# A change to a kernel

A Trainium2 kernel in raw Bass. Each change is traced through the code before it is run; then its result is given, and at the end why.

## The inputs

From the reference program:

~~~python
kernel_name = 'mk_adaln_d2_jaxref_r8_429ca6'
~~~

The reference program's inputs, by name, type and shape:

~~~text
L0_attn_x: float32 [32, 256, 128]
L0_attn_w_q: float32 [128, 128]
L0_attn_w_k: float32 [128, 128]
L0_attn_w_v: float32 [128, 128]
L0_attn_g_q: float32 [8]
L0_attn_g_k: float32 [8]
L0_attn_w_o: float32 [128, 128]
L0_attn_b_o: float32 [128]
L0_attn_gamma: float32 [128]
L0_attn_beta: float32 [128]
L0_ffn_controller: float32 [128, 32, 4]
L0_ffn_f1: float32 [128, 32, 4, 32]
L0_ffn_bias: float32 [32, 4, 32]
L0_ffn_f2: float32 [32, 4, 32, 128]
L0_c: float32 [32, 128]
L0_wmod: float32 [128, 768]
L1_attn_Wq: float32 [128, 128]
L1_attn_bq: float32 [128]
L1_attn_Wk: float32 [128, 128]
L1_attn_bk: float32 [128]
L1_attn_Wv: float32 [128, 128]
L1_attn_bv: float32 [128]
L1_attn_Wo: float32 [128, 128]
L1_attn_bo: float32 [128]
L1_ffn_w1_w: float32 [512, 128]
L1_ffn_w1_s: float32 [512]
L1_ffn_w2_w: float32 [512, 128]
L1_ffn_w2_s: float32 [512]
L1_ffn_h1_w: float32 [512, 512]
L1_ffn_h1_s: float32 [512]
L1_ffn_h2_w: float32 [512, 512]
L1_ffn_h2_s: float32 [512]
L1_ffn_w3_w: float32 [128, 512]
L1_ffn_w3_s: float32 [128]
L1_c: float32 [32, 128]
L1_wmod: float32 [128, 768]
~~~

## The kernel

This version passes the check below. Parts that the changes do not touch are left out, as marked.

~~~python
from contextlib import ExitStack
import numpy as np
import concourse.bass as bass
from concourse import mybir
F32 = mybir.dt.float32
F32R = mybir.dt.float32r
F16 = mybir.dt.float16
BF16 = mybir.dt.bfloat16
I32 = mybir.dt.int32
ALU = mybir.AluOpType
ACT = mybir.ActivationFunctionType
AX = mybir.AxisListType
P = 128
B = 32
T = 256
D = 128
TT = T // P
H = 16
HD = D // H
G = 4
MOD = 6 * D
LN_EPS = 1e-5
CHUNKS = 8
UNIT = 257
UNIT_PAD = 260
ROW_CA0, ROW_SA0, ROW_GA0, ROW_GABO0, ROW_CB0, ROW_SB0, ROW_GB0, ROW_GA1, ROW_GABO1 = range(9)
ROWS = 9
SA, CA, GA, SB, CB, GB = range(6)
# ... lines 29 to 34 stand in the diff
def bf16_parts(row):
# ... lines 36 to 40 left out
def wait(eng, sem, n):
    if isinstance(n, int) and n <= 0:
        return
    eng.wait_ge(sem, n)
# ... lines 45 to 55 left out
def score_bound(nc, ctx, dram, sbuf, psum):
    def sem(name):
        return dram["semaphores"].enter_context(nc.semaphore("s1_" + name))
    def sb(name, shape, dt=F32):
        return ctx.enter_context(nc.sbuf_tensor("s1_" + name, shape, dt))
    modcol, ident, wqk, bqk, small = (sbuf[k] for k in ("modcol", "ident", "wqk1", "bqk1", "small_scores"))
    squared, most, moved, step = map(sem, ("squared", "most", "moved", "step"))
# ... lines 63 to 100 left out
def setup_phase(nc, ctx, dram, sbuf, psum, attention):
# ... lines 102 to 125 left out
    with nc.Block() as block:
# ... lines 127 to 180 left out
        def _(dve):
# ... lines 182 to 189 left out
            def part(layer, which):
                return mod_ps[:, layer, which * D:(which + 1) * D]
            gates = ((0, GA), (0, GB), (1, GA))
# ... lines 193 to 228 left out
def attention_0(nc, ctx, dram, sbuf, psum, following):
# ... lines 230 to 234 left out
    def sb(name, shape, dt=F32):
        return ctx.enter_context(nc.sbuf_tensor("a0_" + name, shape, dt))
# ... lines 237 to 244 stand in the diff
    by_gate, wg = sb("by_gate", [P, 2, D]), sb("wg", [P, 2, H])
# ... lines 246 to 250 left out
    hT, xnT = [sb(f"hT{i}", [P, T]) for i in range(2)], sb("xnT", [P, T])
# ... lines 252 to 259 stand in the diff
    gT, oT = sb("gT", [P, T]), sb("oT", [P, T])
    unread, ones16 = sb("unread", [P, 1]), sb("ones16", [P, 2], F16)
    SC = [psum[:, 1024 * i:1024 * (i + 1)] for i in range(2)]
    PO = psum[:, 2048:2048 + UNIT]
# ... lines 264 to 270 stand in the diff
    scaled_done, h_done = sem("scaled"), sem("h")
# ... lines 272 to 278 stand in the diff
    scores_ready, probs_ready, heads_done = map(sem, ("scores_ready", "probs_ready", "heads_done"))
    gT_done, oT_done, wo_done, projected, x_biased, x_done = map(
        sem, ("gT", "oT", "wo_gated", "projected", "x_biased", "x_done"))
    vdiag = [bass.AP(tensor=v[:, :, :, :].tensor, offset=v[:, :, :, :].offset,
# ... lines 283 to 294 left out
    def there(b):
        return not isinstance(b, int) or 0 <= b < B
# ... lines 297 to 303 stand in the diff
        wait(sp, mod_norm_loaded, n * 16)
# ... lines 305 to 309 left out
    def rstd(pool, n, moments, vareps, out, moments_done, vareps_done, out_done, used):
        wait(pool, out_done, n)
        pool.wait_ge(moments_done, n + 1)
        nc.gpsimd.tensor_tensor(vareps[:, :], moments[:, :, 1], eps[:, 0:TT], ALU.add).then_inc(vareps_done, 1)
        pool.wait_ge(vareps_done, n + 1)
        wait(pool, used, n)
        nc.gpsimd.tensor_tensor(out[:, :], vareps[:, :], minus_half[:, 0:TT], ALU.pow).then_inc(out_done, 1)
    def modulate(pool, n, p):
# ... lines 318 to 320 left out
        nc.gpsimd.tensor_tensor(scaled[:, :, :], xhat[:, :, :],
                                mod_norm[p][:, 0:1, :].broadcast_to([P, TT, D]), ALU.mult).then_inc(scaled_done, 1)
        pool.wait_ge(scaled_done, n + 1)
        wait(pool, turned, n)
        nc.gpsimd.tensor_tensor(h[:, :, :], scaled[:, :, :],
                                mod_norm[p][:, 1:2, :].broadcast_to([P, TT, D]), ALU.add).then_inc(h_done, 1)
    def norm_1(pool, n):
        rstd(pool, n, moments1, vareps1, rstd1, moments1_done, vareps1_done, rstd1_done, xhat_done)
    def norm_2(pool, n):
        rstd(pool, n, moments2, vareps2, rstd2, moments2_done, vareps2_done, rstd2_done, xn_done)
# ... lines 331 to 346 left out
    def stats_1(dve, n):
# ... lines 348 to 354 left out
    def norm_1a(dve, n):
        moments_of(dve, n, stats1, moments1, stats1_done, moments1_done, xhat_done)
    def norm_1b(dve, n):
        wait(dve, scaled_done, n)
        standardise(dve, n, lambda t: tile(n, t)[:, 0, :], xhat, moments1, rstd1, rstd1_done, xhat_done)
# ... lines 360 to 370 left out
    def part(p, i):
        return stack[p][:, :, :, i, :].rearrange("p k h d -> p (k h) d")
    def normed():
        return qkn[:, :, :, :].rearrange("p k t (h d) -> p (k t h) d", d=HD)
    def run():
        with nc.Block() as block:
# ... lines 377 to 399 left out
            def _(pe):
# ... lines 401 to 407 stand in the diff
                    last.then_inc(turned, 1)
                def project_qk(n):
                    pe.wait_ge(xnT_done, n + 1)
                    wait(pe, qkn_done, n)
                    for t in range(TT):
# ... lines 413 to 420 stand in the diff
                                                    wg[:, :, :].rearrange("p k h -> p (k h)"), start=True, stop=True)
                    if there(b + 1):
                        for t in range(TT):
                            last = nc.tensor.matmul(PV[:, t * D:(t + 1) * D], hT[1 - p][:, t * P:(t + 1) * P], wv[:, :], start=True, stop=True)
# ... lines 425 to 432 stand in the diff
                                                       stack[p][:, 1, t * H + G * g:t * H + G * (g + 1), :, :].rearrange("p h s d -> p (h s d)"),
# ... lines 434 to 453 stand in the diff
                    if c == 0:
                        pe.wait_ge(kT_done, b + 1)
                        pe.wait_ge(qT_done, b + 1)
                    wait(pe, probs_ready, b * CHUNKS + (c - 1))
                    for kb in range(TT):
                        for r in range(2):
                            rows = slice(32 * (r0 + r), 32 * (r0 + r) + 32)
                            last = nc.tensor.matmul(SC[c % 2][:, (TT * r + kb) * T:(TT * r + kb + 1) * T],
                                                    kT[p][rows, g, kb * P:(kb + 1) * P], qT[p][rows, g, :], start=True, stop=True)
                    last.then_inc(scores_ready, 1)
                def heads(b, p, g):
                    if g == 0:
                        wait(pe, oT_done, b)
                        pe.wait_ge(values_done, b + 1)
                    pe.wait_ge(probs_ready, b * CHUNKS + (2 * g + 2))
# ... lines 469 to 481 stand in the diff
                    last.then_inc(projected, 1)
# ... lines 483 to 517 stand in the diff
                def square(n):
                    act.wait_ge(qk_psum, n + 1)
# ... lines 520 to 558 stand in the diff
                def gate_out(n, p):
                    pool.wait_ge(mod_gate_loaded[p], n * 8 + (16 - 8 * p))
                    wait(pool, projected, n - 1)
                    nc.gpsimd.tensor_tensor(wo_gated[p][:, :], wo[:, :], mod_gate[p][:, 0, :], ALU.mult).then_inc(wo_done, 1)
                    pool.wait_ge(xhat_done, n + 1)
                    nc.gpsimd.tensor_tensor(tiles(n), tiles(n), mod_gate[p][:, 1:2, :].broadcast_to([P, TT, D]),
                                            ALU.add).then_inc(x_biased, 1)
                def pair_up(dst, src):
                    return nc.gpsimd.tensor_tensor(dst, src, ones16[:, 0:1].unsqueeze(2).unsqueeze(3).broadcast_to([P, TT * H, 2, HD]), ALU.mult)
                def double_queries(n, p):
# ... lines 569 to 583 stand in the diff
                nc.gpsimd.memset(ones16[:, :], 1.0).then_inc(ones_set, 1)
                pool.wait_ge(ones_set, 1)
# ... lines 586 to 595 stand in the diff
                    wait(dve, newton, n * RSQRT_STEPS)
                    nc.vector.tensor_reduce(norm2[:, :], squares[:, :, :], AX.X, ALU.add).then_inc(norm2_done, 1)
                def newton_step(n, k):
                    if k == 1:
                        dve.wait_ge(norm2_done, n + 1)
                        ins = nc.vector.tensor_scalar(norm2c[:, :], norm2[:, :], NORM_FLOOR, (RSQRT_LEAD * SPLIT_SCALE) ** -2, ALU.max, ALU.mult)
# ... lines 602 to 621 left out
                    if k == 9:
                        wait(dve, gate_in_done, n)
# ... lines 624 to 626 left out
                def scale(n):
                    dve.wait_ge(newton, n * RSQRT_STEPS + RSQRT_STEPS)
                    wait(dve, lo_done, n)
                    nc.vector.tensor_tensor(qkn[:, :, :, :].rearrange("p k t (h d) -> p t k h d", d=HD),
# ... lines 631 to 641 stand in the diff
# ... lines 642 to 644 left out
                def logits_out(n):
                    dve.wait_ge(vl_psum, n + 1)
                    wait(dve, gate_in_done, n)
                    nc.vector.tensor_copy(logits[:, :], PL).then_inc(logits_done, 1)
# ... lines 649 to 655 stand in the diff
                                            rnorm[:, :].rearrange("p (a g r) -> p a r g", a=2 * TT, r=G), ALU.mult).then_inc(gate_in_done, 1)
                def values(n, p):
# ... lines 658 to 666 stand in the diff
                    nc.vector.tensor_copy(kT[p][:, :, :].rearrange("p g k -> p (g k)"), PT16).then_inc(kT_done, 1)
# ... lines 668 to 674 stand in the diff
                    wait(dve, projected, n)
                    nc.vector.scalar_tensor_tensor(out=oT[:, :], in0=PO[:, 0:T], scalar=PO[:, T:UNIT], in1=gT[:, :],
                                                   op0=ALU.add, op1=ALU.mult).then_inc(oT_done, 1)
# ... lines 678 to 713 stand in the diff
                    if ahead:
                        stats_2(dve, b + 3, 1)
# ... lines 716 to 736 stand in the diff
# ... lines 737 to 756 left out
CB_ = 8
# ... lines 758 to 763 left out
def experts_opening(nc, ctx, dram, sbuf):
    def sem(name):
        return dram["semaphores"].enter_context(nc.semaphore("e_" + name))
    def sb(name, shape, dt=F32):
        return ctx.enter_context(nc.sbuf_tensor("e_" + name, shape, dt))
    X, minus_half, eps = (sbuf[k] for k in ("X", "minus_half", "eps"))
# ... lines 770 to 817 left out
def experts_0(nc, ctx, dram, sbuf, psum, opening, following):
    def sem(name):
        return dram["semaphores"].enter_context(nc.semaphore("e_" + name))
    def sb(name, shape, dt=F32):
        return ctx.enter_context(nc.sbuf_tensor("e_" + name, shape, dt))
    X, ident, minus_half, eps = (sbuf[k] for k in ("X", "ident", "minus_half", "eps"))
    ctrl, f1, f2, bias, tie, first_row, piece0 = sbuf["experts"]
    gates = sb("gates", [P, CB_, D])
# ... lines 826 to 851 left out
    turned, turned_done, logits_psum, best_done, takenT_done = map(
        sem, ("turned", "turned_done", "logits_psum", "best", "takenT"))
    sent_done, inner_psum, inner_done, relued_done = map(sem, ("sent", "inner_psum", "inner", "relued"))
    given_psum, given_dve, given_act = map(sem, ("given_psum", "given_dve", "given_act"))
    turned_back, givenT_dve, givenT_act, out_psum, delta_done, x_done = map(
# ... lines 857 to 1056 left out
        def turned_out(eng, copy, done, m, q):
            wait(eng, turned_back, m * TB_ + (q + 1))
            wait(eng, out_psum, m * CB_ + (q // TT - 1))
            copy(givenT[q % 4][:, :, :].rearrange("p g d -> p (g d)"), B_TURN[q % 2]).then_inc(done, 1)
# ... lines 1061 to 1119 left out
            def residual(n):
                wait(pool, delta_done, n + 1)
                nc.gpsimd.tensor_tensor(tiles(n), tiles(n), delta[n % 2][:, :, :], ALU.add).then_inc(x_done, 1)
# ... lines 1123 to 1237 left out
    def sb(name, shape, dt=F32):
        if name not in sbuf["a1"]:
            sbuf["a1"][name] = ctx.enter_context(nc.sbuf_tensor("a1_" + name, shape, dt))
        return sbuf["a1"][name]
    X, ident, minus_half, eps, modcol = (sbuf[k] for k in ("X", "ident", "minus_half", "eps", "modcol"))
# ... lines 1243 to 1246 left out
    xhat, hT = sb("xhat", [P, TT, D]), [sb(f"hT{i}", [P, T]) for i in range(2)]
# ... lines 1248 to 1251 left out
    qT = [sb(f"qT{i}", [P, G, T], F32R) for i in range(2)]
    kT = [sb(f"kT{i}", [P, G, T], F32R) for i in range(2)]
    probs = sb("probs", [P, 4, 2, TT, T])
# ... lines 1255 to 1258 left out
    PT, PQ = psum[:, 2560:3072], psum[:, 3072:3584]
    PV = PT[:, T:2 * T]
# ... lines 1261 to 1263 left out
    turned, hT_done, qk_psum, qk_done, v_psum, values_done = map(sem, ("turned", "hT", "qk_psum", "qk", "v_psum", "values"))
    by_cos_done, rope_products, rope_done, hi_done, stacks_done = map(sem, ("by_cos", "rope_products", "rope", "hi", "stacks"))
    stacks_psum, even_out, odd_out = map(sem, ("stacks_psum", "even_out", "odd_out"))
    scores_ready, probs_ready, heads_done = map(sem, ("scores_ready", "probs_ready", "heads_done"))
    sums_done, sums_turned, recip_done, heads_tok_done = map(sem, ("sums", "sums_turned", "recip", "heads_tok"))
    heads_turned, oT_done, projected, delta_done, x_biased, x_done = map(
        sem, ("heads_turned", "oT", "projected", "delta", "x_biased", "x_done"))
    vdiag = [[bass.AP(tensor=v[:, :, :, :].tensor, offset=v[:, :, :, :].offset + 64 * s,
                      ap=[[TT * H * 32, P], [G * 32, TT * G], [32 + 16, 2], [1, HD]]) for s in range(2)] for v in vpad]
# ... lines 1273 to 1283 left out
    def is_last(b, back=0):
# ... lines 1285 to 1308 left out
        def turn(n):
            pe.wait_ge(xhat_done, n + 1)
            wait(pe, values_done, n - 1)
            for t in range(TT):
                last = nc.tensor.transpose(PT[:, t * P:(t + 1) * P], xhat[:, t, :], ident[:, :])
            last.then_inc(turned, 1)
        def project_qk(n, p):
            pe.wait_ge(hT_done, n + 1)
            wait(pe, odd_out, n * 2)
            for t in range(TT):
                last = nc.tensor.matmul(PQ[:, t * 2 * D:(t + 1) * 2 * D], hT[p][:, t * P:(t + 1) * P], wqk[:, :], start=True, stop=True)
            last.then_inc(qk_psum, 1)
# ... lines 1321 to 1401 left out
        def project_out(n):
            pe.wait_ge(oT_done, n + 1)
            for t in range(TT):
                last = nc.tensor.matmul(PP[:, T + t * D:T + (t + 1) * D], oT[:, t * P:(t + 1) * P], wo[:, :], start=True, stop=True)
            last.then_inc(projected, 1)
# ... lines 1407 to 1534 left out
        def turned_out(n, p):
            dve.wait_ge(turned, n + 1)
            wait(dve, qk_psum, n - 1)
            wait(dve, v_psum, n - 1)
            nc.vector.tensor_scalar(hT[p][:, :], PT[:, 0:T], mod(0, n), mod(1, n), ALU.mult, ALU.add).then_inc(hT_done, 1)
# ... lines 1540 to 1689 left out
    def sb(name, shape, dt=F32):
        sbuf["a1"][name] = ctx.enter_context(nc.sbuf_tensor("a1_" + name, shape, dt))
        return sbuf["a1"][name]
    X, ident, ident16, minus_half, eps, modcol = (sbuf[k] for k in ("X", "ident", "ident16", "minus_half", "eps", "modcol"))
    wqk, bqk, rope = (sbuf[k] for k in ("wqk1", "bqk1", "rope"))
    stats, moments, vareps, rstd = sb("stats", [P, TT, 6]), sb("moments", [P, TT, 2]), sb("vareps", [P, TT]), sb("rstd", [P, TT])
    xhat, hT = sb("xhat", [P, TT, D]), [sb("hT0", [P, T])]
# ... lines 1697 to 1701 left out
    PT, PQ = psum[:, 2560:3072], psum[:, 3072:3584]
    stats_done, moments_done, vareps_done, rstd_done, xhat_done = map(sem, ("stats", "moments", "vareps", "rstd", "xhat"))
    turned, hT_done, qk_psum, qk_done, v_psum, values_done = map(sem, ("turned", "hT", "qk_psum", "qk", "v_psum", "values"))
    by_cos_done, rope_products, rope_done, hi_done, stacks_done = map(sem, ("by_cos", "rope_products", "rope", "hi", "stacks"))
    kstack_psum, qstack_psum, kT_done, qT_done = map(sem, ("kstack_psum", "qstack_psum", "kT", "qT"))
# ... lines 1707 to 1712 left out
    def turn(pe, n):
        pe.wait_ge(xhat_done, n + 1)
        wait(pe, values_done, n - 1)
        wait(pe, qT_done, n - 1)
        for t in range(TT):
            last = nc.tensor.transpose(PT[:, t * P:(t + 1) * P], xhat[:, t, :], ident[:, :])
        last.then_inc(turned, 1)
    def project_qk(pe, n, p):
        pe.wait_ge(hT_done, n + 1)
        wait(pe, kT_done, n - 1)
        for t in range(TT):
            last = nc.tensor.matmul(PQ[:, t * 2 * D:(t + 1) * 2 * D], hT[p][:, t * P:(t + 1) * P], wqk[:, :], start=True, stop=True)
        last.then_inc(qk_psum, 1)
# ... lines 1726 to 1755 left out
    def turned_out(dve, n, p):
        dve.wait_ge(turned, n + 1)
        wait(dve, qk_psum, n - 1)
        wait(dve, v_psum, n - 1)
        nc.vector.tensor_scalar(hT[p][:, :], PT[:, 0:T], mod(0, n), mod(1, n), ALU.mult, ALU.add).then_inc(hT_done, 1)
# ... lines 1761 to 1800 left out
    def sb(name, shape, dt=F32):
        if name not in sbuf["a1"]:
            sbuf["a1"][name] = ctx.enter_context(nc.sbuf_tensor("a1_" + name, shape, dt))
        return sbuf["a1"][name]
    X, ident, ident16 = (sbuf[k] for k in ("X", "ident", "ident16"))
# ... lines 1806 to 1808 left out
    hT, qstack, kstack = opening["hT"], opening["qstack"], opening["kstack"]
# ... lines 1810 to 1812 left out
    qT = [sb(f"qT16_{i}", [P, G, T], F16) for i in range(2)]
    kT = [sb(f"kT16_{i}", [P, G, T], F16) for i in range(2)]
    probs = sb("probs", [P, 4, 2, TT, T])
# ... lines 1816 to 1818 left out
    PT, PQ = psum[:, 2560:3072], psum[:, 3072:3584]
    PV = PT[:, T:2 * T]
    PP = psum[:, 3584:4096]
    PT16, PQ16 = PT.bitcast(F16), PQ.bitcast(F16)
    mod_gate_loaded = [sem(f"mod_gate_loaded{i}") for i in range(2)]
    xhat_done, hT_done, qk_done, v_psum, values_done, stacks_done = map(sem, ("xhat", "hT", "qk", "v_psum", "values", "stacks"))
    zeroed, ones_done = map(sem, ("zeroed", "ones"))
    kstack_psum, qstack_psum, kT_done, qT_done = map(sem, ("kstack_psum", "qstack_psum", "kT", "qT"))
    scores_ready, probs_ready, heads_done = map(sem, ("scores_ready", "probs_ready", "heads_done"))
    sums_done, sums_turned, recip_done, heads_tok_done = map(sem, ("sums", "sums_turned", "recip", "heads_tok"))
    heads_turned, oT_done, wo_done, projected, x_biased, x_done = map(
        sem, ("heads_turned", "oT", "wo_gated", "projected", "x_biased", "x_done"))
    vdiag = [[bass.AP(tensor=v[:, :, :, :].tensor, offset=v[:, :, :, :].offset + 64 * s,
                      ap=[[TT * H * 32, P], [G * 32, TT * G], [32 + 16, 2], [1, HD]]) for s in range(2)] for v in vpad]
# ... lines 1833 to 1839 left out
    def there(b):
        return not isinstance(b, int) or 0 <= b < B
# ... lines 1842 to 1871 left out
        def turn_queries(n, p):
            pe.wait_ge(values_done, n + 1)
            for t in range(TT):
                for g in range(G):
                    src = qstack[p][:, t * H + G * g:t * H + G * (g + 1), :, :].rearrange("p h s d -> p (h s d)")
                    last = nc.tensor.transpose(PT16[:, g * T + t * P:g * T + (t + 1) * P], src, ident16[:, :])
            last.then_inc(qstack_psum, 1)
# ... lines 1879 to 1915 left out
        def project_out(n, p):
            pe.wait_ge(oT_done, n + 1)
            pe.wait_ge(wo_done, n + 1)
            for t in range(TT):
                last = nc.tensor.matmul(PP[:, T + t * D:T + (t + 1) * D], oT[:, t * P:(t + 1) * P], wo_gated[p][:, :], start=True, stop=True)
            last.then_inc(projected, 1)
# ... lines 1922 to 2031 left out
        def queries_out(n, p):
            dve.wait_ge(qstack_psum, n + 1)
            wait(dve, scores_ready, n * CHUNKS - CHUNKS)
            nc.vector.tensor_copy(qT[p][:, :, :].rearrange("p g k -> p (g k)"), PT16).then_inc(qT_done, 1)
# ... lines 2036 to 2048 left out
        def residual(n):
            dve.wait_ge(projected, n + 1)
            dve.wait_ge(x_biased, n + 1)
            nc.vector.tensor_tensor(tiles(n), tiles(n), PP[:, T:2 * T].rearrange("p (t d) -> p t d", t=TT), ALU.add).then_inc(x_done, 1)
# ... lines 2053 to 2121 left out
    def sb(name, shape, dt=F32):
        sbuf["ffn"][name] = ctx.enter_context(nc.sbuf_tensor("ffn_" + name, shape, dt))
        return sbuf["ffn"][name]
    X, ident, minus_half, eps, modcol = (sbuf[k] for k in ("X", "ident", "minus_half", "eps", "modcol"))
# ... lines 2126 to 2129 left out
    stats_done, moments_done, vareps_done, rstd_done, xhat_done, turned = map(
        sem, ("stats", "moments", "vareps", "rstd", "xhat", "turned"))
    full_done, hi_done, lo_done, psum_done = map(sem, ("full0", "hi0", "lo0", "psum0"))
# ... lines 2133 to 2167 left out
    def turn(pe, n):
        pe.wait_ge(xhat_done, n + 1)
        wait(pe, full_done, n)
        for t in range(FTT):
            last = nc.tensor.transpose(turned_psum[:, t * P:(t + 1) * P], xhat[:, t, :], ident[:, :])
        last.then_inc(turned, 1)
# ... lines 2174 to 2204 left out
def ffn_1(nc, ctx, dram, sbuf, psum, split, opening):
# ... lines 2206 to 2210 left out
    def sb(name, shape, dt=F32):
        if name not in sbuf["ffn"]:
            sbuf["ffn"][name] = ctx.enter_context(nc.sbuf_tensor("ffn_" + name, shape, dt))
        return sbuf["ffn"][name]
    X, ident = sbuf["X"], sbuf["ident"]
# ... lines 2216 to 2224 left out
    hi_done, lo_done = [sem(f"hi{i}") for i in range(4)], [sem(f"lo{i}") for i in range(4)]
# ... lines 2226 to 2228 left out
    y_done, turned_back, x_done = sem("y"), sem("turned_back"), sem("x_done")
# ... lines 2230 to 2245 left out
    def is_last(n, back=0):
# ... lines 2247 to 2277 left out
        def turn(n):
            wait(pe, x_done, n - 3)
            opening["turn"](pe, n)
# ... lines 2281 to 2332 left out
    def scalar(act):
# ... lines 2334 to 2341 left out
        def gelu(layer, n, m):
            act.wait_ge(psum_done[layer], n * KH + (m + 1))
            wait(act, psum_done[layer + 1], n * sums[layer + 1])
            nc.scalar.activation(full[layer + 1][:, m, :], bank[m % 2], ACT.Gelu,
                                 scale=scales[:, 1 + layer, m:m + 1]).then_inc(full_done[layer + 1], 1)
            if split:
                nc.scalar.activation(hi[layer + 1][:, m, :], bank[m % 2], ACT.Gelu,
                                     scale=scales[:, 1 + layer, m:m + 1]).then_inc(hi_done[layer + 1], 1)
# ... lines 2350 to 2396 left out
    def vector(dve):
# ... lines 2398 to 2416 left out
        def residual(n):
            dve.wait_ge(turned_back, n + 1)
            nc.vector.tensor_tensor(tiles(n), tiles(n), bank[6].rearrange("p (t d) -> p t d", t=FTT), ALU.add).then_inc(x_done, 1)
# ... lines 2420 to 2448 left out
def adaln_program(nc, ins, out):
    with ExitStack() as ctx:
        def sb(name, shape, dt=F32):
            return ctx.enter_context(nc.sbuf_tensor(name, shape, dt))
        psum_all = ctx.enter_context(nc.psum_tensor("psum_all", [P, 8 * 512], F32))
        psum = psum_all[:, :]
        X = sb("X", [P, B * TT, D])
# ... lines 2456 to 2462 stand in the diff
                        for lo in range(0, n, CHECK)]
# ... lines 2464 to 2466 left out
        dram = {
            "x": x_view, "table": table,
            "condT": [ins["c0T"], ins["c1T"]], "wmod": [ins["wmod0"], ins["wmod1"]],
            "bo": [ins["bo0"], ins["bo1"]], "check_pieces": check_pieces,
        }
        dram["semaphores"] = ctx
        dram["table_stored"] = ctx.enter_context(nc.semaphore("table_stored"))
        dram["first_x_loaded"] = [ctx.enter_context(nc.semaphore(f"first_x_loaded{n}")) for n in range(FIRST)]
# ... lines 2475 to 2481 stand in the diff
        dram["loads"] += [
# ... lines 2483 to 2494 left out
        with ExitStack() as layer:
            def sbe(name, shape, dt=F32):
                return layer.enter_context(nc.sbuf_tensor(name, shape, dt))
# ... lines 2498 to 2507 left out
            with ExitStack() as part:
# ... lines 2509 to 2515 stand in the diff
                    (sbuf["wqk0"][:, :], ins["wqk0"]), (sbuf["wv0"][:, :], ins["wv0"]), (sbuf["wo0"][:, :], ins["wo0"]),
# ... lines 2517 to 2520 left out
                dram["fills"] += [(v[:, :, :, :], 0.0) for v in sbuf["vpad"]]
# ... lines 2522 to 2528 left out
        with ExitStack() as layer:
            def sb2(name, shape, dt=F32):
                return layer.enter_context(nc.sbuf_tensor(name, shape, dt))
# ... lines 2532 to 2539 left out
            with ExitStack() as part:
                def sb1(name, shape, dt=F32):
                    return part.enter_context(nc.sbuf_tensor(name, shape, dt))
# ... lines 2543 to 2629 left out
~~~

## The check

Each version is built for the chip and then run in the instruction-level simulator with its race detector on. The run must end, and the outputs must be finite and agree with the reference within bounds. A version can fail by a data race, a semaphore race, a deadlock, NaN or inf, wrong values, a read of memory that it has not written, or a refusal by the build. The simulator fills memory that was never written with NaN and refuses most reads of bytes that still belong to an earlier tile. The race detector takes semaphore waits and drains, with what follows from them, as order. Queue order serves between TensorE's matmuls and transposes, except in the row-tile case below; on another engine it does not order a compute instruction's write after an earlier compute instruction's read, whatever the distance. It also counts as data races, when nothing orders them, two engines on one PSUM bank and 32-partition quadrant, reads included; two matmuls from different row tiles of one tiling mode into one bank and quadrant; and two Pool instructions in which different Q7 cores both read or both write the same 16 partitions, the cores being counted from each operand's start partition. A wait on an engine's compute instruction covers its earlier compute instructions. Most reads of SBUF or PSUM bytes last written under another tensor's name are refused, padding included.

## Change 1, to the kernel above

~~~diff
--- before.py
+++ after.py
@@ -29,6 +29,7 @@
 NORM_FLOOR = 1e-24
 SPLIT_SCALE = 64.0
 COLLAPSE, SHARPNESS = 0.27, 15.0
+GATE_MIDDLE, GATE_SPREAD = 0.625, 0.375
 RSQRT_MAGIC = float(0x5F3759DF)
 RSQRT_STEPS = 9
 RSQRT_LEAD = 0.375
@@ -237,8 +238,8 @@
     X, ident, ident16 = sbuf["X"], sbuf["ident"], sbuf["ident16"]
     vpad, probs = sbuf["vpad"], sbuf["probs"]
     wqk, wv, wo, gammacol, betacol, gqk = (sbuf[k] for k in ("wqk0", "wv0", "wo0", "gamma", "beta", "gqk"))
-    minus_half, eps, biases = sbuf["minus_half"], sbuf["eps"], sbuf["biases"]
-    tanh_bias, gate_k_bias, gate_q_bias = (biases[:, i:i + 1] for i in range(3))
+    minus_half, eps = sbuf["minus_half"], sbuf["eps"]
+    tanh_bias = -COLLAPSE * SHARPNESS
     mod_norm = [sb(f"mod_norm{i}", [P, 2, D]) for i in range(2)]
     mod_gate = [sb(f"mod_gate{i}", [P, 2, D]) for i in range(2)]
     wo_gated = [sb(f"wo_gated{i}", [P, D]) for i in range(2)]
@@ -252,8 +253,8 @@
     squares, qkn = sb("squares", [P, 64, HD]), sb("qkn", [P, 2, TT, D])
     norm2, norm2c, seed, rnorm = (sb(n, [P, 64]) for n in ("norm2", "norm2c", "seed", "rnorm"))
     nw = [sb(f"newton{i}", [P, 64]) for i in range(6)]
-    logits, gate_in, gate_tanh = sb("logits", [P, 64]), sb("gate_in", [P, 64]), sb("gate_tanh", [P, 2, TT, H])
-    gate_k, gate_q = sb("gate_k", [P, TT * H]), [sb(f"gate_q{i}", [P, TT, D]) for i in range(2)]
+    logits, gate_in, tanh_k = sb("logits", [P, 64]), sb("gate_in", [P, 64]), sb("tanh_k", [P, TT * H])
+    tanh_q = [sb(f"tanh_q{i}", [P, TT, D]) for i in range(2)]
     stack = [sb(f"stack{i}", [P, 2, TT * H, 4, HD], F16) for i in range(2)]
     qT = [sb(f"qT{i}", [P, G, T], F16) for i in range(2)]
     kT = [sb(f"kT{i}", [P, G, T], F16) for i in range(2)]
@@ -264,7 +265,7 @@
     PT, PQ = psum[:, 2560:3072], psum[:, 3072:3584]
     PV, PL = PT[:, 0:T], PT[:, T:T + 64]
     PG, PP = psum[:, 3584:3840], psum[:, 3840:4096]
-    PT16 = PT.bitcast(F16)
+    PT16, PG16 = PT.bitcast(F16), psum[:, 3584:4096].bitcast(F16)
     ones_set, x_loaded, mod_norm_loaded, wg_done = map(sem, ("ones_set", "x_loaded", "mod_norm_loaded", "wg"))
     mod_gate_loaded = [sem(f"mod_gate_loaded{i}") for i in range(2)]
     stats1_done, moments1_done, vareps1_done, rstd1_done, xhat_done = map(sem, ("stats1", "moments1", "vareps1", "rstd1", "xhat"))
@@ -272,7 +273,7 @@
     stats2_done, moments2_done, vareps2_done, rstd2_done, xn_done = map(sem, ("stats2", "moments2", "vareps2", "rstd2", "xn"))
     turned, hT_done, xnT_done, qk_psum, vl_psum = map(sem, ("turned", "hT", "xnT", "qk_psum", "vl_psum"))
     squares_done, norm2_done, newton, qkn_done, logits_done = map(sem, ("squares", "norm2", "newton", "qkn", "logits"))
-    gate_in_done, gate_tanh_done, gates_done, values_done = map(sem, ("gate_in", "gate_tanh", "gates", "values"))
+    gate_in_done, gates_done, values_done = map(sem, ("gate_in", "gates", "values"))
     hi_done, lo_done, key_stacked, query_stacked, qT_done, kT_done = map(
         sem, ("hi", "lo", "key_stacked", "query_stacked", "qT", "kT"))
     kstack_psum, qstack_psum, gates_psum = map(sem, ("kstack_psum", "qstack_psum", "gates_psum"))
@@ -297,7 +298,7 @@
     def up_to(n):
         return min(n, B) if isinstance(n, int) else n
     def every(eng, step):
-        for b in range(-3, B + 2):
+        for b in range(-3, B + 1):
             step(b, b % 2)
     def load(sp, n, p):
         wait(sp, h_done, n - 1)
@@ -401,7 +402,8 @@
                 def turn(n):
                     pe.wait_ge(h_done, n + 1)
                     pe.wait_ge(xn_done, n + 1)
-                    wait(pe, qT_done, n - 1)
+                    wait(pe, values_done, n - 1)
+                    wait(pe, logits_done, n)
                     for i, src in enumerate((h, xn)):
                         for t in range(TT):
                             last = nc.tensor.transpose(PT[:, (i * TT + t) * P:(i * TT + t + 1) * P], src[:, t, :], ident[:, :])
@@ -413,8 +415,8 @@
                         last = nc.tensor.matmul(PQ[:, t * 2 * D:(t + 1) * 2 * D], xnT[:, t * P:(t + 1) * P], wqk[:, :], start=True, stop=True)
                     last.then_inc(qk_psum, 1)
                 def project_logits_v(b, p):
-                    pe.wait_ge(hT_done, up_to(b + 3))
                     pe.wait_ge(xnT_done, up_to(b + 3))
+                    wait(pe, kT_done, up_to(b + 2))
                     if there(b + 2):
                         for t in range(TT):
                             last = nc.tensor.matmul(PL[:, t * 2 * H:(t + 1) * 2 * H], xnT[:, t * P:(t + 1) * P],
@@ -425,8 +427,7 @@
                     last.then_inc(vl_psum, 1)
                 def turn_keys(n, p):
                     pe.wait_ge(key_stacked, n + 1)
-                    pe.wait_ge(values_done, n + 1)
-                    pe.wait_ge(logits_done, up_to(n + 2))
+                    pe.wait_ge(xnT_done, up_to(n + 2))
                     for t in range(TT):
                         for g in range(G):
                             last = nc.tensor.transpose(PT16[:, g * T + t * P:g * T + (t + 1) * P],
@@ -434,20 +435,20 @@
                                                        ident16[:, :])
                     last.then_inc(kstack_psum, 1)
                 def turn_queries(n, p):
-                    pe.wait_ge(kT_done, n + 1)
                     pe.wait_ge(query_stacked, n + 1)
+                    wait(pe, x_done, n - 2)
+                    wait(pe, gT_done, n - 1)
                     for t in range(TT):
                         for g in range(G):
-                            last = nc.tensor.transpose(PT16[:, g * T + t * P:g * T + (t + 1) * P],
+                            last = nc.tensor.transpose(PG16[:, g * T + t * P:g * T + (t + 1) * P],
                                                        stack[p][:, 0, t * H + G * g:t * H + G * (g + 1), :, :].rearrange("p h s d -> p (h s d)"),
                                                        ident16[:, :])
                     last.then_inc(qstack_psum, 1)
                 def turn_gates(n, p):
                     pe.wait_ge(gates_done, n + 1)
-                    wait(pe, gT_done, n)
-                    wait(pe, x_done, n - 1)
+                    pe.wait_ge(qT_done, up_to(n + 2))
                     for t in range(TT):
-                        last = nc.tensor.transpose(PG[:, t * P:(t + 1) * P], gate_q[p][:, t, :], ident[:, :])
+                        last = nc.tensor.transpose(PG[:, t * P:(t + 1) * P], tanh_q[p][:, t, :], ident[:, :])
                     last.then_inc(gates_psum, 1)
                 def scores(b, p, c):
                     g, r0 = c // 2, c % 2 * 2
@@ -469,13 +470,12 @@
                     for kb in range(TT):
                         for r in range(G):
                             last = nc.tensor.matmul(PO[32 * r:32 * r + 32, :], vpad[p][:, kb, G * r + g, :],
-                                                    probs[:, (2 * g + r // 2) % 4, r % 2, kb, 0:UNIT],
+                                                    probs[:, 2 * g + r // 2, r % 2, kb, 0:UNIT],
                                                     start=(g == 0 and kb == 0), stop=(g == G - 1 and kb == TT - 1))
                     last.then_inc(heads_done, 1)
                 def project_out(n, p):
                     pe.wait_ge(oT_done, n + 1)
                     pe.wait_ge(wo_done, n + 1)
-                    pe.wait_ge(gT_done, up_to(n + 2))
                     wait(pe, x_done, n)
                     for t in range(TT):
                         last = nc.tensor.matmul(PP[:, t * D:(t + 1) * D], oT[:, t * P:(t + 1) * P], wo_gated[p][:, :], start=True, stop=True)
@@ -483,35 +483,40 @@
                 def step(b, p):
                     if isinstance(b, int) and b == -2:
                         pe.wait_ge(wg_done, 2)
-                    for pair in range(CHUNKS // 2):
-                        if there(b):
-                            scores(b, p, 2 * pair)
-                            scores(b, p, 2 * pair + 1)
-                        if pair == 0:
-                            if isinstance(b, int) and b == 0:
-                                turn(2)
-                            if there(b - 1):
-                                heads(b - 1, 1 - p, G - 1)
-                            if isinstance(b, int) and b == B:
-                                bound_sums(pe)
-                            if there(b + 2):
-                                project_qk(b + 2)
-                            if there(b + 2) or there(b + 1):
-                                project_logits_v(b, p)
-                        elif there(b):
-                            heads(b, p, pair - 1)
-                        if pair == 1 and there(b + 1):
-                            turn_keys(b + 1, 1 - p)
-                        if pair == 2:
-                            if there(b + 1):
-                                turn_queries(b + 1, 1 - p)
-                            if there(b):
-                                turn_gates(b, p)
-                        if pair == 3:
-                            if there(b - 1):
-                                project_out(b - 1, 1 - p)
-                            if there(b + 3) and not (isinstance(b, int) and b == -1):
-                                turn(b + 3)
+                    if there(b):
+                        scores(b, p, 0)
+                        scores(b, p, 1)
+                    if b == 0:
+                        turn(2)
+                    if there(b + 2):
+                        project_qk(b + 2)
+                    if there(b + 1):
+                        turn_keys(b + 1, 1 - p)
+                        turn_queries(b + 1, 1 - p)
+                    if there(b):
+                        scores(b, p, 2)
+                        scores(b, p, 3)
+                    if there(b - 1):
+                        heads(b - 1, 1 - p, 2)
+                        heads(b - 1, 1 - p, 3)
+                    if b == B:
+                        bound_sums(pe)
+                    if there(b):
+                        scores(b, p, 4)
+                        scores(b, p, 5)
+                    if there(b + 2) or there(b + 1):
+                        project_logits_v(b, p)
+                    if there(b):
+                        turn_gates(b, p)
+                    if there(b - 1):
+                        project_out(b - 1, 1 - p)
+                    if there(b + 3) and b != -1:
+                        turn(b + 3)
+                    if there(b):
+                        scores(b, p, 6)
+                        scores(b, p, 7)
+                        heads(b, p, 0)
+                        heads(b, p, 1)
                 every(pe, step)
             @block.scalar
             def _(act):
@@ -520,39 +525,50 @@
                     wait(act, norm2_done, n)
                     nc.scalar.activation(squares[:, :, :].rearrange("p a d -> p (a d)"), PQ, ACT.Square).then_inc(squares_done, 1)
                 def gate(n, p):
+                    by_kind = gate_in[:, :].rearrange("p (t k v) -> p t k v", t=TT, k=2)
                     act.wait_ge(gate_in_done, n + 1)
-                    wait(act, gates_done, n)
-                    nc.scalar.activation(gate_tanh[:, :, :, :].rearrange("p k t v -> p t k v"),
-                                         gate_in[:, :].rearrange("p (t k v) -> p t k v", t=TT, k=2),
-                                         ACT.Tanh, scale=0.5 / SPLIT_SCALE).then_inc(gate_tanh_done, 1)
                     wait(act, gates_psum, n - 1)
+                    nc.scalar.activation(tanh_q[p][:, :, :].rearrange("p t (v d) -> p t v d", d=HD),
+                                         by_kind[:, :, 0, :].unsqueeze(3).broadcast_to([P, TT, H, HD]), ACT.Tanh, scale=0.5 / SPLIT_SCALE)
                     wait(act, values_done, n)
-                    act.wait_ge(gate_tanh_done, n + 1)
-                    nc.scalar.activation(gate_k[:, :], gate_tanh[:, 1, :, :].rearrange("p t v -> p (t v)"), ACT.Identity,
-                                         bias=gate_k_bias, scale=0.375)
-                    nc.scalar.activation(gate_q[p][:, :, :].rearrange("p t (v d) -> p (t v) d", d=HD),
-                                         gate_tanh[:, 0, :, :].rearrange("p t v -> p (t v)").unsqueeze(2).broadcast_to([P, TT * H, HD]),
-                                         ACT.Identity, bias=gate_q_bias, scale=0.1875).then_inc(gates_done, 1)
+                    nc.scalar.activation(tanh_k[:, :].rearrange("p (t v) -> p t v", t=TT), by_kind[:, :, 1, :],
+                                         ACT.Tanh, scale=0.5 / SPLIT_SCALE).then_inc(gates_done, 1)
                 def gT_out(n):
                     act.wait_ge(gates_psum, n + 1)
+                    wait(act, projected, n)
                     wait(act, oT_done, n)
-                    nc.scalar.copy(gT[:, :], PG).then_inc(gT_done, 1)
+                    nc.scalar.activation(gT[:, :], PG, ACT.Identity, bias=GATE_MIDDLE * GATE_SPREAD / 2,
+                                         scale=GATE_SPREAD ** 2 / 2).then_inc(gT_done, 1)
+                def hT_out(n, p):
+                    act.wait_ge(turned, n + 1)
+                    wait(act, vl_psum, n)
+                    nc.scalar.copy(hT[p][:, :], PT[:, 0:T]).then_inc(hT_done, 1)
+                def split_high(n, p):
+                    act.wait_ge(qkn_done, n + 1)
+                    wait(act, kstack_psum, n - 1)
+                    wait(act, qstack_psum, n - 1)
+                    nc.scalar.copy(part(p, 0), normed()).then_inc(hi_done, 1)
                 def prob(b, c):
                     act.wait_ge(scores_ready, b * CHUNKS + (c + 1))
-                    wait(act, heads_done, b * G + (c // 2 - 1))
-                    nc.scalar.activation(probs[:, c % 4, :, :, 0:T].rearrange("p r k q -> p (r k) q"),
+                    wait(act, heads_done, b * G - G + (c // 2 + 1))
+                    nc.scalar.activation(probs[:, c, :, :, 0:T].rearrange("p r k q -> p (r k) q"),
                                          SC[c % 2].rearrange("p (a q) -> p a q", q=T), ACT.Tanh,
                                          bias=tanh_bias, scale=SHARPNESS / SPLIT_SCALE ** 2).then_inc(probs_ready, 1)
                 def step(b, p):
                     for c in range(CHUNKS):
                         if there(b):
                             prob(b, c)
-                        if c == 0 and there(b + 1):
+                        if c == 0 and there(b + 2):
+                            square(b + 2)
+                        if c == 1 and there(b + 1):
                             gate(b + 1, 1 - p)
-                        if c == 1 and there(b + 2):
-                            square(b + 2)
-                        if c == 5 and there(b):
-                            gT_out(b)
+                        if c == 5:
+                            if there(b):
+                                gT_out(b)
+                            if there(b + 3):
+                                hT_out(b + 3, 1 - p)
+                            if there(b + 2):
+                                split_high(b + 2, p)
                 every(act, step)
             @block.gpsimd
             def _(pool):
@@ -569,15 +585,14 @@
                     pool.wait_ge(lo_done, n + 1)
                     pair_up(stack[p][:, 0, :, 3:1:-1, :], stack[p][:, 0, :, 0:2, :]).then_inc(query_stacked, 1)
                 def step(b, p):
-                    fresh = there(b + 3) and not (isinstance(b, int) and b == -3)
-                    if fresh:
-                        norm_1(pool, b + 3)
+                    if there(b + 3) and b != -3:
                         modulate(pool, b + 3, 1 - p)
+                        norm_2(pool, b + 3)
                     if there(b):
                         gate_out(b, p)
-                    if fresh:
-                        norm_2(pool, b + 3)
-                    if isinstance(b, int) and b in (B - 2, B - 1):
+                    if there(b + 4):
+                        norm_1(pool, b + 4)
+                    if b in (B - 2, B - 1):
                         following["root"](pool, b - (B - 2))
                     if there(b + 2):
                         double_queries(b + 2, p)
@@ -586,10 +601,9 @@
                 every(pool, step)
             @block.vector
             def _(dve):
-                def turned_out(n, p):
-                    dve.wait_ge(turned, n + 1)
+                def xnT_out(n):
+                    dve.wait_ge(hT_done, n + 1)
                     wait(dve, vl_psum, n)
-                    nc.vector.tensor_copy(hT[p][:, :], PT[:, 0:T]).then_inc(hT_done, 1)
                     nc.vector.tensor_scalar(xnT[:, :], PT[:, T:2 * T], gammacol[:, :], betacol[:, :], ALU.mult, ALU.add).then_inc(xnT_done, 1)
                 def square_sums(n):
                     dve.wait_ge(squares_done, n + 1)
@@ -631,11 +645,6 @@
                                             PQ.rearrange("p (t k h d) -> p t k h d", t=TT, k=2, d=HD),
                                             rnorm[:, :].rearrange("p (t k h) -> p t k h", t=TT, k=2).unsqueeze(4).broadcast_to([P, TT, 2, H, HD]),
                                             ALU.mult).then_inc(qkn_done, 1)
-                def split_high(n, p):
-                    dve.wait_ge(qkn_done, n + 1)
-                    wait(dve, kstack_psum, n - 1)
-                    wait(dve, qstack_psum, n - 1)
-                    nc.vector.tensor_copy(part(p, 0), normed()).then_inc(hi_done, 1)
                 def split_low(n, p):
                     dve.wait_ge(hi_done, n + 1)
                     nc.vector.tensor_tensor(part(p, 1), normed(), part(p, 0), ALU.subtract).then_inc(lo_done, 1)
@@ -649,7 +658,7 @@
                 def gate_sums(n):
                     dve.wait_ge(newton, n * RSQRT_STEPS + RSQRT_STEPS)
                     dve.wait_ge(logits_done, n + 1)
-                    wait(dve, gate_tanh_done, n)
+                    wait(dve, gates_done, n)
                     def by_value(ap):
                         return ap.rearrange("p (a r g) -> p a r g", a=2 * TT, r=G)
                     nc.vector.tensor_tensor(by_value(gate_in[:, :]), by_value(logits[:, :]),
@@ -658,9 +667,10 @@
                     dve.wait_ge(vl_psum, n + 2)
                     dve.wait_ge(gates_done, n + 1)
                     wait(dve, heads_done, n * G - G)
-                    nc.vector.tensor_tensor(vdiag[p], PV.rearrange("p (a r d) -> p a r d", r=G, d=HD),
-                                            gate_k[:, :].rearrange("p (a r) -> p a r", r=G).unsqueeze(3).broadcast_to([P, TT * G, G, HD]),
-                                            ALU.mult).then_inc(values_done, 1)
+                    tanh_of = tanh_k[:, :].rearrange("p (a r) -> p a r", r=G).unsqueeze(3).broadcast_to([P, TT * G, G, HD])
+                    nc.vector.scalar_tensor_tensor(out=vdiag[p], in0=tanh_of, scalar=GATE_MIDDLE / GATE_SPREAD,
+                                                   in1=PV.rearrange("p (a r d) -> p a r d", r=G, d=HD),
+                                                   op0=ALU.add, op1=ALU.mult).then_inc(values_done, 1)
                 def keys_out(n, p):
                     dve.wait_ge(kstack_psum, n + 1)
                     wait(dve, scores_ready, n * CHUNKS - CHUNKS)
@@ -668,7 +678,7 @@
                 def queries_out(n, p):
                     dve.wait_ge(qstack_psum, n + 1)
                     wait(dve, scores_ready, n * CHUNKS - CHUNKS)
-                    nc.vector.tensor_copy(qT[p][:, :, :].rearrange("p g k -> p (g k)"), PT16).then_inc(qT_done, 1)
+                    nc.vector.tensor_copy(qT[p][:, :, :].rearrange("p g k -> p (g k)"), PG16).then_inc(qT_done, 1)
                 def heads_out(n):
                     dve.wait_ge(heads_done, n * G + G)
                     dve.wait_ge(gT_done, n + 1)
@@ -678,36 +688,22 @@
                 def residual(n):
                     dve.wait_ge(projected, n + 1)
                     dve.wait_ge(x_biased, n + 1)
+                    dve.wait_ge(gT_done, up_to(n + 2))
                     nc.vector.tensor_tensor(tiles(n), tiles(n), PP.rearrange("p (t d) -> p t d", t=TT), ALU.add).then_inc(x_done, 1)
                 def step(b, p):
-                    older, old, new, next_, turns = there(b - 2), there(b - 1), there(b + 1), there(b + 2), there(b + 3)
-                    ahead = turns and not (isinstance(b, int) and b == -3)
+                    old, new, next_ = there(b - 1), there(b + 1), there(b + 2)
+                    turns, fresh = there(b + 3), there(b + 4)
+                    ahead = turns and b != -3
                     def newton_of(*ks):
                         if next_:
                             for k in ks:
                                 newton_step(b + 2, k)
-                    if ahead:
-                        stats_1(dve, b + 3)
-                    if older:
-                        residual(b - 2)
-                    if ahead:
-                        norm_1a(dve, b + 3)
-                    if old:
-                        heads_out(b - 1)
-                    if isinstance(b, int) and b == B:
-                        bound_reduces(dve)
-                    if new:
-                        values(b + 1, 1 - p)
-                    if next_:
-                        logits_out(b + 2)
-                    if ahead:
-                        norm_1b(dve, b + 3)
                     if next_:
                         square_sums(b + 2)
-                    newton_of(1)
                     if new:
                         keys_out(b + 1, 1 - p)
-                    newton_of(2)
+                        queries_out(b + 1, 1 - p)
+                    newton_of(1, 2)
                     if ahead:
                         stats_2(dve, b + 3, 0)
                     newton_of(3)
@@ -716,21 +712,33 @@
                     newton_of(4)
                     if ahead:
                         norm_2a(dve, b + 3)
+                    if old:
+                        heads_out(b - 1)
+                    if b == B:
+                        bound_reduces(dve)
                     newton_of(5, 6)
-                    if new:
-                        queries_out(b + 1, 1 - p)
-                    newton_of(7, 8, 9)
                     if ahead:
                         norm_2b(dve, b + 3)
+                    if new:
+                        values(b + 1, 1 - p)
+                    if next_:
+                        logits_out(b + 2)
+                    newton_of(7, 8, 9)
                     if next_:
                         scale(b + 2)
+                    if old:
+                        residual(b - 1)
+                    if fresh:
+                        stats_1(dve, b + 4)
+                        norm_1a(dve, b + 4)
+                    if turns:
+                        xnT_out(b + 3)
+                    if next_:
                         gate_sums(b + 2)
-                    if turns:
-                        turned_out(b + 3, 1 - p)
-                    if next_:
-                        split_high(b + 2, p)
                         split_low(b + 2, p)
                         double_keys(b + 2, p)
+                    if fresh:
+                        norm_1b(dve, b + 4)
                     if isinstance(b, int) and b == B - 1:
                         following["modulate"](dve, 0)
                         following["centre"](dve, 1)
@@ -2456,7 +2464,7 @@
         sbuf = {
             "X": X, "ident": sb("ident", [P, P]), "ident16": sb("ident16", [P, P], F16),
             "modcol": sb("modcol", [P, 5, B]), "minus_half": sb("minus_half", [P, 8]),
-            "eps": sb("eps", [P, 8]), "biases": sb("biases", [P, 3]),
+            "eps": sb("eps", [P, 8]),
             "small_scores": sb("small_scores", [1, 1], I32), "exact_weights": sb("exact_weights", [1, 1], I32),
         }
         check_pieces = [ins[k][:, lo:lo + CHECK] for k, n in (("w1", HID), ("w2", HID), ("h1", KH * HID), ("h2", KH * HID), ("w3", KH * D))
@@ -2475,7 +2483,6 @@
         dram["out"], dram["out_stored"] = out_view, ctx.enter_context(nc.semaphore("out_stored"))
         dram["loads"] = [(sbuf["ident"][:, :], ins["ident"])]
         dram["fills"] = [(sbuf["minus_half"][:, :], -0.5), (sbuf["eps"][:, :], LN_EPS)]
-        dram["fills"] += [(sbuf["biases"][:, i:i + 1], v) for i, v in enumerate((-COLLAPSE * SHARPNESS, 0.625, 0.3125))]
         dram["experts_loaded"], dram["ffn_loaded"] = ctx.enter_context(nc.semaphore("experts_loaded")), ctx.enter_context(nc.semaphore("ffn_loaded"))
         sbuf["wqk1"], sbuf["wv1"], sbuf["wo1"] = sb("wqk1", [P, 2 * D]), sb("wv1", [P, D]), sb("wo1", [P, D])
         sbuf["bqk1"], sbuf["bv1"], sbuf["rope"] = sb("bqk1", [P, 2 * D]), sb("bv1", [P, TT * D]), sb("rope", [P, 2, TT, HD])
@@ -2509,7 +2516,7 @@
                 def sb0(name, shape, dt=F32):
                     return part.enter_context(nc.sbuf_tensor(name, shape, dt))
                 sbuf["vpad"] = [sb0(f"vpad{i}", [P, TT, H, 32]) for i in range(2)]
-                sbuf["probs"] = sb0("probs", [P, 4, 2, TT, UNIT_PAD])
+                sbuf["probs"] = sb0("probs", [P, CHUNKS, 2, TT, UNIT_PAD])
                 sbuf["wqk0"], sbuf["wv0"], sbuf["wo0"] = sb0("wqk0", [P, 2 * D]), sb0("wv0", [P, D]), sb0("wo0", [P, D])
                 sbuf["gamma"], sbuf["beta"], sbuf["gqk"] = sb0("gammacol", [P, 1]), sb0("betacol", [P, 1]), sb0("gqk", [P, 2, D])
                 dram["loads"] += [
~~~

### Trace

1. Hunks in order.
- New constants GATE_MIDDLE and GATE_SPREAD.
- `biases` goes; `tanh_bias` becomes the float -4.05.
- gate_tanh/gate_k/gate_q become tanh_k and tanh_q[2].
- PG16 is an F16 view of `psum[:, 3584:4096]` (bank 7).
- gate_tanh_done goes.
- `every` ends at b=32 instead of 33.
- PE waits change: turn, project_logits_v, turn_keys, turn_queries (now bank 7), turn_gates, project_out. heads loses `% 4` on probs.
- PE step order is rewritten.
- ACT: gate writes two tanhs; gT_out gains an affine; hT_out and split_high arrive; prob uses slot c.
- Pool order: modulate, norm_2, gate_out, norm_1(b+4).
- DVE: xnT_out, gate_sums, values, queries_out from PG16, residual, step order.
- The biases tensor and its fill go; probs gets 8 slots.

2. Gate algebra. Old key gate: 0.625 + 0.375·tanh. New: values multiplies PV by (tanh + 0.625/0.375), which is the old gate / 0.375. Old query gate: 0.3125 + 0.1875·tanh. New gT: 0.1171875 + 0.0703125·tanh, which is 0.375 times the old one. The product is unchanged. The ones column times vpad also scales with the key gate, so `PO[:, T:UNIT]` keeps its proportion. Values close.

3. Immediate bias. The Trainium skill on ScalarE gives ACTIVATE scale and bias as immediates or pointers. `tanh_bias` and the Identity bias are such numbers. The builder's handling of a float is not printed; no fault is established.

4. Space and fill. probs grows by 4·2·2·260·4 = 16640 bytes per partition; the total cannot be formed. The write of column 256 of probs is in left-out lines, so whether it covers slots 4 to 7 cannot be read off.

5. Startup. b=-3: PE turn(0), ACT hT_out(0), DVE stats_1(1), norm_1a(1), xnT_out(0), Pool norm_1(1), DVE norm_1b(1). b=-2: project_qk(0), square(0), the newton steps, logits(0). Then turn(1) waits logits_done ≥ 1, from logits_out(0), which needs vl_psum 1. b=-1: project_qk(1), turn_keys(0), turn_queries(0), project_logits_v waits kT_done ≥ 1.
Could xnT_out(2) at b=-1 stall for ever? It waits hT_done ≥ 3, and ACT waits turned ≥ 3 from turn(2) at PE b=0. PE first issues scores(0,0) and (0,1), needing kT and qT 1 and no probs. turn(2) needs values_done 1 and logits_done 2, both earlier on DVE. No cycle.

6. Middle trip b=5. ACT prob(5,0) waits heads_done ≥ 17, heads(4,0), issued at the end of PE step 4. prob(5,4) waits 19 and prob(5,6) waits 20; heads(4,2) and (4,3) come after scores(5,3), which needs only probs through (5,1). Those probs need 17. No cycle, and each of the eight probs slots is free before reuse. heads_out(4) then needs gT_done 5, from ACT step 4. gT_out(5) waits gates_psum 6, projected 5 and oT_done 5; project_out(4) needs oT_done 5 only from DVE heads_out(4). This closes.

7. Bank 5. PE writes turned, keys, PV and PL; ACT hT_out and DVE xnT_out read, the latter after hT_done. turn_keys(b+1) must follow values(b) and logits_out(b+1). For most b, turn(b+2) has waited for them in the step before. At b=30, turn(32) does not exist, so is the read still covered? `pe.wait_ge(key_stacked, n + 1)` asks 32, from double_keys(31) in DVE step 29, issued after values(30) and logits_out(31) of that step. Covered. project_logits_v waits kT_done for the key read-out.

8. Bank 7, middle trip b=5: turn_queries(6) waits x_done ≥ 4 (residual(3)) and gT_done ≥ 5 (gT_out(4)). turn_gates(5) waits qT_done ≥ 7. project_out(4) follows on PE. gT_out(5) waits projected 5. residual(4) waits gT_done 6. Every pair is ordered. The cover for residual(b-2) ahead of turn_gates(b) is the x_done wait in turn_queries(b+1), because turn_gates has lost its own `wait(pe, x_done, n - 1)`.

9. Bank 7, b=31. `if there(b + 1)` is false (32 is not below B), so turn_queries(32) and its x_done ≥ 30 wait do not occur. turn_gates(31) waits gates_done ≥ 32 and qT_done ≥ up_to(33) = 32, then transposes into PG, bank 7, all quadrants. residual(29) reads PP, columns 3840:4096, the same bank and partitions, in DVE step 30. Is it ordered by another wait?
- qT_done 32 comes from queries_out(31), in DVE step 30 near its start, before heads_out(29), values(31) and residual(29). It does not cover residual(29).
- gates_done 32 is ACT gate(31) in step 30; it waits gate_in_done 32 (DVE step 29) and values_done 31 (values(30), DVE step 29).
- gT_out(30) waits oT_done 30, which is heads_out(29), still before residual(29). In fact residual(29) waits for gT_done 31, so it comes after this ACT instruction.
- scores(31,0..5) wait kT 32, qT 32 and probs_ready up to 252, prob(31,3). ACT in steps 30 and 31 up to there waits only scores_ready, heads_done, gates_psum and projected besides the above; hT_out, split_high, square and gate(32) are absent.
- heads(30,0) waits oT_done 30 and values_done 31; heads(30,2) and (30,3) only probs_ready. project_out(29) waits x_done ≥ 29, residual(28). project_logits_v is skipped at b=31.
- `wait(pe, x_done, n)` asking 30 sits in project_out(30), issued after turn_gates(31).
Nothing orders the DVE read before the PE write.

10. Is gT_out(30)'s ACT read of PG ordered before turn_gates(31)? Yes: probs_ready 252 comes from a later ACT instruction. Only the residual read is exposed. The Trainium skill on PSUM says two engines on one bank and quadrant collide even at disjoint columns, so PG against PP is no escape.

11. Remaining places. Last trip b=32: residual(31) waits projected 32 and gT_done up_to(33) = 32; both arrive. The shortened range loses no residual. values(n) waits heads_done 4n-4, enough for vpad[p]. hT_out waits vl_psum n, which covers the V matmul of n-2 on that buffer. tanh_q[p] waits gates_psum n-1, tanh_k waits values_done n; both close.

12. Weighing: no cycle or wrong value was found. The unordered pair residual(29) / turn_gates(31) exists on every schedule as a missing order. The forecast is a data race on PSUM bank 7; the smaller doubts are the float bias and SBUF space.

Verdict before the run: it fails with a data race (chance of passing: 12 in 100).

### Result

The version was refused by the build.

~~~text
AssertionError: scalar_tensor_tensor: out lowers to [[1024, 128], [128, 8], [40, 4], [1, 8]], which has 3 free dimensions of more than one element; the compiler back end takes at most two besides the partition dimension (contiguous dimensions merge: slice or rearrange the operand so that they do, or issue one scalar_tensor_tensor per outer index) (the compiler back end: "ScalarTensorTensor instruction requires 2D or 3D inputs")
  line 754, in _: every(dve, step)
  line 302, in every: step(b, b % 2)
  line 723, in step: values(b + 1, 1 - p)
  line 671, in values: nc.vector.scalar_tensor_tensor(out=vdiag[p], in0=tanh_of, scalar=GATE_MIDDLE / GATE_SPREAD,
~~~

## Trying a fix

The build refuses `scalar_tensor_tensor` in `values`: its out, `vdiag[p]`, lowers to 128 partitions and three free dimensions, [128, 8], [40, 4] and [1, 8], where two are allowed. The steps 128, 40 and 1 cannot merge, since 4·40 is not 128 and 8·1 is not 40. The change set this off by replacing `tensor_tensor`, which had taken the same out, with the fused form. A repair that keeps the fused form has to hand over two free dimensions: fixing r leaves [128, 8] and [1, 8] in four instructions, against eight when the outer index is fixed; the increment belongs on the last. The other printed `scalar_tensor_tensor`, in `heads_out`, has one free dimension. The refusal also hid the race that step 9 names, so `turn_gates` regains its `x_done` wait.

~~~diff
--- before.py
+++ after.py
@@ -447,4 +447,5 @@
                 def turn_gates(n, p):
                     pe.wait_ge(gates_done, n + 1)
+                    wait(pe, x_done, n - 1)
                     pe.wait_ge(qT_done, up_to(n + 2))
                     for t in range(TT):
@@ -668,8 +669,12 @@
                     dve.wait_ge(gates_done, n + 1)
                     wait(dve, heads_done, n * G - G)
-                    tanh_of = tanh_k[:, :].rearrange("p (a r) -> p a r", r=G).unsqueeze(3).broadcast_to([P, TT * G, G, HD])
-                    nc.vector.scalar_tensor_tensor(out=vdiag[p], in0=tanh_of, scalar=GATE_MIDDLE / GATE_SPREAD,
-                                                   in1=PV.rearrange("p (a r d) -> p a r d", r=G, d=HD),
-                                                   op0=ALU.add, op1=ALU.mult).then_inc(values_done, 1)
+                    tanh_of = tanh_k[:, :].rearrange("p (a r) -> p a r", r=G)
+                    for r in range(G):
+                        last = nc.vector.scalar_tensor_tensor(out=vdiag[p][:, :, r, :],
+                                                              in0=tanh_of[:, :, r].unsqueeze(2).broadcast_to([P, TT * G, HD]),
+                                                              scalar=GATE_MIDDLE / GATE_SPREAD,
+                                                              in1=PV.rearrange("p (a r d) -> p a r d", r=G, d=HD)[:, :, r, :],
+                                                              op0=ALU.add, op1=ALU.mult)
+                    last.then_inc(values_done, 1)
                 def keys_out(n, p):
                     dve.wait_ge(kstack_psum, n + 1)
~~~

Each slice has two free dimensions in all three tensors, and the four cover the old output once; a wait on the last covers the earlier three. At b=31 `turn_gates` now asks `x_done` 30, from `residual(29)` in DVE step 30, which needs only PE work up to step 30, so no cycle arises. For earlier trips `turn_queries` already asks that count. The remaining risks are left-out fills of the wider `probs` and orders that the refusal hid. Chance of passing: 77 in 100.

The patched version passed the check.

The run confirms that the build accepts the four sliced instructions in `values` and that the check then passes; the patched version was not run on a chip. The patch cures the fault and keeps the fused form, at the price of three more instructions a call. The `x_done` wait adds order only at n = 31, since `turn_queries` asks the same count on earlier trips. No run tested that hunk alone, so the race stays unproven.

## Why change 1 failed

The build's message gives the rule: after contiguous dimensions merge, a `scalar_tensor_tensor` operand may keep at most two free dimensions. Before the change `values` wrote the same diagonal with `tensor_tensor`, which the build accepted, so the lines were protected by the choice of instruction. The inputs would fit: in `in0` a and r merge ahead of a step of 0, and `in1` is contiguous.

On a chip. The build refuses this version, so no program exists and nothing reaches a chip.

The trace in hindsight. The algebra of step 2 holds, but the step left the gap: it checked the numbers of `values` and wrote "Values close." without asking whether `scalar_tensor_tensor` accepts `out=vdiag[p]`. The broadcast `[P, TT * G, G, HD]` already showed an 8 by 4 by 8 shape, and the printed layer-1 `vdiag` shows the same kind of diagonal, whose steps cannot merge. Step 12 then went wrong: it forecast a data race, where the build refused the version, and named only the float bias and SBUF space as smaller doubts. The patched version keeps the immediate biases and the larger `probs`, and it passed, so both doubts were unfounded.

Step 9's race between `residual(29)` and `turn_gates(31)` stands on a recount, but no run showed it: the patched version already has `wait(pe, x_done, n - 1)` in `turn_gates`, which asks for 30 at n = 31. Even if real, it could not be the first failure, since the build refuses earlier.

To carry over. For any `scalar_tensor_tensor`, one that replaces a `tensor_tensor` included, write each operand's lowered pattern, merge contiguous dimensions and count what remains: the build takes at most two free dimensions of more than one element. A strided diagonal output can break this while both inputs fit.
